# A change to a kernel

A Trainium2 kernel in raw Bass. Each change is traced through the code before it is run; then its result is given, and at the end why.

## The inputs

From the reference program:

~~~python
kernel_name = 'mk_decoder_postln_d2_seqx_r8_5cd9e2'
~~~

The reference program's inputs, by name, type and shape:

~~~text
x: float32 [32, 64, 128]
ctx_1024: float32 [32, 64, 128]
L0_attn_ln1_g: float32 [128]
L0_attn_ln1_b: float32 [128]
L0_attn_ln2_g: float32 [128]
L0_attn_ln2_b: float32 [128]
L0_attn_W1: float32 [128, 512]
L0_attn_b1: float32 [512]
L0_attn_W2: float32 [512, 128]
L0_attn_b2: float32 [128]
L0_xattn_Wq: float32 [128, 128]
L0_xattn_bq: float32 [128]
L0_xattn_Wk: float32 [128, 128]
L0_xattn_bk: float32 [128]
L0_xattn_Wv: float32 [128, 128]
L0_xattn_bv: float32 [128]
L0_xattn_Wo: float32 [128, 128]
L0_xattn_bo: float32 [128]
L0_ffn_wg: float32 [128, 8]
L0_ffn_w1: float32 [8, 128, 512]
L0_ffn_b1: float32 [8, 512]
L0_ffn_w2: float32 [8, 512, 128]
L0_ffn_b2: float32 [8, 128]
L1_attn_W_write: float32 [128, 128]
L1_attn_W_read: float32 [128, 128]
L1_attn_decay: float32 []
L1_attn_log_alpha: float32 []
L1_xattn_w: float32 [128]
L1_xattn_u: float32 [128]
L1_ffn_attention_mask: float32 [4, 1, 512, 512]
L1_ffn_position_ids: int32 [4, 512]
L1_ffn_router_w: float32 [128, 1]
L1_ffn_router_b: float32 [1]
L1_ffn_wq: float32 [128, 128]
L1_ffn_wk: float32 [128, 128]
L1_ffn_wv: float32 [128, 128]
L1_ffn_wo: float32 [128, 128]
L1_ffn_w1: float32 [128, 512]
L1_ffn_w2: float32 [512, 128]
L1_ffn_ln1: float32 [128]
L1_ffn_ln2: float32 [128]
~~~

## The kernel

This version passes the check below. Parts that the changes do not touch are left out, as marked.

~~~python
from contextlib import ExitStack
import numpy as np
import concourse.bass as bass
from concourse import mybir
F32 = mybir.dt.float32
BF16 = mybir.dt.bfloat16
I32 = mybir.dt.int32
ALU = mybir.AluOpType
ACT = mybir.ActivationFunctionType
AX = mybir.AxisListType.X
B, S, D = 32, 64, 128
T = B * S
P = 128
NT = T // P
NQ = NT // 4
H, HD = 16, 8
F = 512
FC = F // P
E, TOPK = 8, 2
CAP = TOPK * ((T + E - 1) // E)
CT = CAP // P
LN_EPS = 1e-5
RMS_EPS = 1e-6
NEG = -1e30
KEEP = int(0.125 * S)
NSEL = KEEP - 1
BPS = P // KEEP
NS = B // BPS
BT = NT // NS
VW = 2 * (HD + 1)
def constants():
# ... lines 32 to 52 left out
    c["row_index"] = np.tile(p[None, :], (P, 1))
    c["decay_steps"] = np.maximum(p[None, :] - 1 - p[:, None], 0)
    c["causal"] = same & (p[None, :] > p[:, None]) & (pos[:, None] > 0)
    c["steps"] = np.tile(np.maximum(k - 1.0, 0.0)[None], (P, 8))
    c["carry"] = np.tile((k > 0)[None], (P, 8))
# ... lines 58 to 67 left out
    at, cols = {}, []
# ... lines 69 to 73 left out
        at[name] = (n, a.shape[1])
# ... lines 75 to 78 left out
def build(nc, io):
    with ExitStack() as ctx:
# ... lines 81 to 84 left out
        x_tok = sb("x_tok", [NT, D])
        x_side = sb("x_side", [NT, D])
        work = sb("work", [NT, D])
        xT0 = sb("xT0", [T + 1])
        xT = xT0[:, 1:T + 1]
        ctxT = sb("ctxT", [T])
        q_diag = sb("q_diag", [NT, 2, P])
        k_comp = sb("k_comp", [NT, 2, S])
        v_pair = sb("v_pair", [B, H // 2, VW])
        k_heads = sb("k_heads", [2, 2, 8, S])
        probs = sb("probs", [2, H * S])
        probsT = sb("probsT", [2, H * S])
# ... lines 97 to 102 left out
        stats = sb("stats", [NT, 6])
        mv = sb("mv", [NT, 2])
# ... lines 105 to 111 left out
        rows = sb("rows", [8, D])
# ... lines 113 to 120 left out
        mw1 = sb("mw1", [E, F])
        mw2 = sb("mw2", [E, FC, D])
# ... lines 123 to 127 left out
        wcomb = sb("wcomb", [4 * P])
        decay = sb("decay", [P])
        seq_mask = sb("seq_mask", [3, P])
        pos_i = sb("pos_i", [NT], I32)
        w_pos = sb("w_pos", [2, NT])
        fqkv = sb("fqkv", [3 * D])
        wqkv = sb("wqkv", [3 * D])
        fwo = sb("fwo", [D])
        fw1 = sb("fw1", [F])
        fw2 = sb("fw2", [FC, D])
        slot_x0 = sb("slot_x0", [NS, D])
        slot_x = sb("slot_x", [NS, D])
        slot_wp = sb("slot_wp", [2 * NS])
        slot_mask = sb("slot_mask", [NS, S])
# ... lines 142 to 158 left out
        def fetched(k, t):
            return x_side[:, t] if k == 0 else k_comp[:, t].rearrange("p g s -> p (g s)")
        with_b2 = routing[:, :].rearrange("p (t d) -> p t d", d=D)
        def route(name, n):
            return routing[:, ROUTE[name]:ROUTE[name] + n]
        def sel(t):
            return mw1[:, t // 4, (t % 4) * P:(t % 4 + 1) * P]
        def selT(t):
            return mw1[:, 4 + t // 4, (t % 4) * P:(t % 4 + 1) * P]
        def rope_z(g, which, half):
# ... lines 169 to 175 stand in the diff
            return hT[:, q % 2, i]
        def con_at(name):
            a, n = CONST_AT[name]
            return con[:, a:a + n]
        ident = con_at("ident")
        COL = {"bq": 0, "bk": 2, "b1": 4, "u": 8, "w": 9, "ln1": 10, "ln2": 11, "router": 12, "decay": 13,
               "log_alpha": 14, "router_b": 15, "half_alpha": 16, "log_gamma": 17, "ed": 18, "eg": 19, "t": 20, "t2": 21, "t3": 22, "bq_scaled": 23}
        def col(name, n=1):
            return cols[:, COL[name]:COL[name] + n]
        bank = ctx.enter_context(nc.psum_tensor("bank", [P, 8, 512], F32))
# ... lines 186 to 199 left out
        def names(stage, *what):
            return {n: sem(f"{stage}_{n}") for n in what}
        class Chain:
            def __init__(self, eng, s):
                self.eng, self.s, self.n = eng, s, 0
            def mark(self, ins):
                self.n += 1
                ins.then_inc(self.s, 1)
                return self.n
            def wait(self, n):
                self.eng.wait_ge(self.s, n)
            def __call__(self, ins):
                self.wait(self.mark(ins))
        def end_stage(eng, n):
            eng.drain().then_inc(stage_end, 1)
            eng.wait_ge(stage_end, 4 * n)
        ATT = ("spread", "scores", "shifted", "exp", "transposed", "evacuated", "weighted", "taken", "seeded", "max", "pad")
        att = {s: names(s, *(ATT if s == "cross" else ATT[:-2])) for s in ("self", "cross", "slots")}
# ... lines 218 to 225 stand in the diff
        s_kv, s_q, s_v_free, s_k_free, s_q_free = (sem(n) for n in ("s_kv", "s_q", "s_v_free", "s_k_free", "s_q_free"))
        s_oT, s_oTs, s_wo = sem("s_oT"), sem("s_oTs"), sem("s_wo")
        s_r = names("route", "logits", "chosen", "ranks", "gap", "exp", "slots", "hot", "found")
        s_moe = names("experts", "zeroed", "stored", "turned", "xT", "out")
# ... lines 230 to 237 stand in the diff
        def head_view(ap):
            return ap.rearrange("p (h k) -> p h k", k=S)
        def o_view(i):
            return bank[:, 6 + i % 2, 0:H * (HD + 1)].rearrange("p (h e) -> p h e", e=HD + 1)
        def att_spread(pool, s, n, before=None, after=None):
            hm = con_at("head_of_row")[:, None, :, None].to_broadcast([P, 2, 8, S])
            for i in range(n):
                if before:
                    before(i)
                if i >= 2:
                    pool.wait_ge(s["scores"], i - 1)
# ... lines 249 to 252 left out
        def att_pe(pe, s, n, mask_lhs, mask_of, seed, have_q=None, have_v=None):
            def scores(i):
# ... lines 255 to 266 left out
                last.then_inc(s["scores"], 1)
            def turn(i):
                pe.wait_ge(s["exp"], i + 1)
# ... lines 270 to 275 left out
            def weigh(i):
                if have_v:
                    have_v(i)
                pe.wait_ge(s["evacuated"], i + 1)
                if i >= 2:
                    pe.wait_ge(s["taken"], i - 1)
                for b in (0, 1):
                    for hp in range(H // 2):
                        at = hp * P + b * S
                        last = nc.tensor.matmul(bank[b * S:(b + 1) * S, 6 + i % 2, hp * VW:(hp + 1) * VW],
                                                probsT[:, i % 2, at:at + S], v_pair[:, 2 * i + b, hp],
                                                start=True, stop=True)
                last.then_inc(s["weighted"], 1)
# ... lines 289 to 318 left out
        def att_dve(dve, s, n, pad, link, also=None):
            def step(i, j):
# ... lines 321 to 354 left out
                if j is not None:
                    link.wait(have_r)
                    nc.vector.tensor_tensor(work[:, j].rearrange("p (h d) -> p h d", d=HD), o_view(j)[:, :, 0:HD],
                                            r[:, :, None].to_broadcast([P, H, HD]), ALU.mult).then_inc(s["taken"], 1)
            for i in range(n + 3):
                step(i if i < n else None, i - 3 if i >= 3 else None)
        def ln_stats(s, t):
            def f(link):
                link(nc.vector.bn_stats(stats[:, t], work[:, t]))
                nc.vector.bn_aggr(mv[:, t], stats[:, t]).then_inc(s["stats"], 1)
            return f
        def ln_apply(dve, s, t, out):
            dve.wait_ge(s["rstd"], s["quads"] + t // 4 + 1)
            return nc.vector.tensor_scalar(out, work[:, t], mv[:, t, 0:1], rstd[:, t:t + 1], ALU.subtract, ALU.mult)
        def ln_dve(dve, s, link, head, tail, lag=8):
            summed, told = {}, {}
            for t in range(NT + lag):
                if t < NT:
                    summed[t] = link.mark(head(t))
                if 1 <= t <= NT:
                    link.wait(summed[t - 1])
                    told[t - 1] = link.mark(nc.vector.bn_stats(stats[:, t - 1], work[:, t - 1]))
                if 2 <= t <= NT + 1:
                    link.wait(told[t - 2])
                    nc.vector.bn_aggr(mv[:, t - 2], stats[:, t - 2]).then_inc(s["stats"], 1)
                if t >= lag:
                    tail(t - lag)
        def rstd_of(pool, s, q, link, eps=LN_EPS):
            t = 4 * q
            pool.wait_ge(s["stats"], s["tiles"] + t + 4)
            link(nc.gpsimd.tensor_scalar(var_e[:, t:t + 4], mv[:, t:t + 4, 1], eps, None, ALU.add))
            nc.gpsimd.tensor_tensor(rstd[:, t:t + 4], var_e[:, t:t + 4], neg_half[:, t:t + 4], ALU.pow).then_inc(s["rstd"], 1)
        def ln_pool(pool, s, link, eps=LN_EPS):
# ... lines 388 to 396 stand in the diff
                last = nc.tensor.transpose(bank[:, bk, j * P:(j + 1) * P], src[:, t], ident)
# ... lines 398 to 404 stand in the diff
                 (mw2[:, :, :, :], "mw2"), (mb1[:, :, :], "mb1"), (mb2[:, :, :], "mb2"),
                 (wcomb[:, 0:2 * P], "w_read_write"), (seq_mask[:, :, :], "seq_mask"), (pos_i[:, :], "pos"),
                 (fqkv[:, :], "fqkv"), (fwo[:, :], "L1_ffn_wo"), (fw1[:, :], "L1_ffn_w1"), (fw2[:, :, :], "fw2"))
        N_W = len(LOADS) + 1
        AHEAD = 4
        CON_FIRST = sum(CONST_AT["head_of_row"])
        @block.sync
        def _(sp):
            sp.dma_start(con[:, 0:CON_FIRST], io["const"][:, 0:CON_FIRST]).then_inc(s_con, 16)
            for q in range(NQ):
                sp.dma_start(k_comp[:, 4 * q:4 * q + 4], io["k_self"][:, 4 * q:4 * q + 4]).then_inc(s_k_in[q], 16)
                sp.dma_start(v_rows[:, 512 * q:512 * (q + 1)], io["v_self"][:, 512 * q:512 * (q + 1)]).then_inc(s_v_in[q], 16)
            sp.dma_start(x_tok[:, :, :], io["x"]).then_inc(s_x, 16)
# ... lines 418 to 421 left out
            sp.dma_start(choice_rows[0:TOPK * T, :].rearrange("(n p) d -> p n d", p=P),
                         hT[:, 0, 0, None, 0:D].to_broadcast([P, TOPK * NT, D])).then_inc(s_moe["zeroed"], 16)
            sp.wait_ge(s_w, 16 * N_W)
            sp.wait_ge(s_x, 16)
            for q in range(NQ):
                sp.wait_ge(ln["ln4"]["y"], ln["ln4"]["tiles"] + 4 * q + 4)
                sp.dma_start(token_rows[q * 512:(q + 1) * 512, :].rearrange("(n p) d -> p n d", p=P),
                             x_tok[:, 4 * q:4 * q + 4]).then_inc(s_moe["stored"], 16)
# ... lines 430 to 432 left out
            for q in range(NQ):
                for k, dst in ((0, x_side[:, 4 * q:4 * q + 4]), (1, k_comp[:, 4 * q:4 * q + 4].rearrange("p t g s -> p t (g s)"))):
                    at = k * T + q * 512
                    sp.dma_start(dst, choice_rows[at:at + 512, :].rearrange("(n p) d -> p n d", p=P)).then_inc(s_fetch[q], 16)
            for q in range(NQ):
                sp.wait_ge(ln["ln8"]["y"], ln["ln8"]["tiles"] + 4 * q + 4)
# ... lines 439 to 442 left out
        def _(pool):
            link = Chain(pool, s_pool)
            tt, ts = nc.gpsimd.tensor_tensor, nc.gpsimd.tensor_scalar
# ... lines 446 to 476 left out
            for q in range(NQ):
                pool.wait_ge(ln["ln3"]["y"], ln["ln3"]["tiles"] + 4 * q + 4)
# ... lines 479 to 492 left out
            pool.wait_ge(s_r["slots"], 1)
            for e in range(AHEAD):
                fetch(e)
            for e in range(E):
                pool.wait_ge(s_moe["out"], e + 1)
                for j in range(CT):
                    at = e * CT + j
                    nc.gpsimd.indirect_dma_start(
                        out=choice_rows[:, :], out_offset=bass.IndirectOffsetOnAxis(ap=place[:, 1, at:at + 1], axis=0),
# ... lines 502 to 518 stand in the diff
                tt(slot_s[:, 4:6], slot_s[:, 2:4], neg_half[:, 0:2], ALU.pow).then_inc(s_slot["rms"], 1)
            rms(1)
            pool.wait_ge(s_slot["keys"], 1)
            att_spread(pool, att["slots"], NS)
            rms(2)
            ln_pool(pool, ln["ln8"], link)
            end_stage(pool, 1)
        @block.tensor
        def _(pe):
            mm, tr = nc.tensor.matmul, nc.tensor.transpose
            def cols4(bk, j, n=P):
                return bank[:, bk, j * n:(j + 1) * n]
# ... lines 531 to 535 left out
            pe.wait_ge(att["self"]["taken"], NT)
            pe.wait_ge(s_w, 16 * N_W)
            for q in range(NQ + 1):
                if q < NQ:
                    ln_pe(pe, ln["ln1"], q, x_side)
                    pe.wait_ge(ln["ln1"]["yT_out"], q + 1)
# ... lines 542 to 563 left out
            def keys_values(q):
# ... lines 565 to 568 left out
                for j in range(8):
                    at = (8 * q + j) * S
# ... lines 571 to 606 left out
                        pe.wait_ge(ln["ln4"]["stats"], ln["ln4"]["tiles"] + 4 * (u - 1))
# ... lines 608 to 627 left out
            last.then_inc(s_r["found"], 1)
            tr(bank[:, 3, 0:P], wcomb[:, P:2 * P], ident).then_inc(s_lin["w"], 1)
            pe.wait_ge(s_lin["w_sb"], 1)
            mm(bank[:, 2, 0:P], wcomb[:, 0:P], wcomb[:, 2 * P:3 * P], start=True, stop=True).then_inc(s_lin["w"], 1)
            pe.wait_ge(s_lin["w_sb"], 2)
            def turn_in(e):
                pe.wait_ge(s_moe_in[e], 16 * CT)
                if e >= 2:
                    pe.wait_ge(s_moe["xT"], e - 1)
# ... lines 637 to 640 left out
            for e in range(E + 1):
                if e < E:
                    pe.wait_ge(s_moe["xT"], e + 1)
                    for f in range(FC):
                        if e >= 1:
                            pe.wait_ge(s_mhT, FC * (e - 1) + f + 1)
                        mm(bank[:, f], mw1[:, e, f * P:(f + 1) * P], probs[:, e % 2, 0:512], start=True, stop=True)                            .then_inc(s_mh, 1)
                if e == 0:
                    turn_in(1)
                if e >= 1:
# ... lines 651 to 653 left out
                        pe.wait_ge(s_moe["out"], v - 1)
                    for j in range(4):
                        for f in range(FC):
                            last = mm(cols4(4 + v % 2, j), hT[:, v % 2, f, j * P:(j + 1) * P], mw2[:, v, f],
                                      start=f == 0, stop=f == FC - 1)
# ... lines 659 to 741 stand in the diff
                    last = tr(cols4(bk, j), sel(4 * q + j), ident)
                last.then_inc(s_sel["turned"], 1)
            pe.wait_ge(s_slot["hn"], 1)
            pe.wait_ge(s_sel["selT"], NQ)
            for g in range(NS):
# ... lines 747 to 765 left out
            pe.wait_ge(att["slots"]["taken"], NS)
# ... lines 767 to 783 left out
            for g in range(NS):
                for f in range(FC):
                    at = 1024 + f * 256 + g * P
# ... lines 787 to 796 left out
        def _(act):
            link = Chain(act, s_act)
            A, cp = nc.scalar.activation, nc.scalar.copy
# ... lines 800 to 833 left out
            for q in range(NQ):
                if q < NQ:
                    act.wait_ge(s_oT, q + 1)
                    if q >= 2:
                        act.wait_ge(s_wo, 4 * (q - 1))
                    cp(probsT[:, q % 2, 0:512], bank[:, q % 2]).then_inc(s_oTs, 1)
            for q in range(NQ):
                ln_act(act, ln["ln4"], q)
            act.wait_ge(s_r["gap"], 1)
# ... lines 843 to 848 stand in the diff
            A(decay[:, :], con_at("decay_steps"), ACT.Exp, scale=col("log_gamma")).then_inc(s_lin["consts"], 1)
            act.wait_ge(s_lin["w"], 1)
            cp(wcomb[:, 2 * P:3 * P], bank[:, 3, 0:P]).then_inc(s_lin["w_sb"], 1)
            act.wait_ge(s_lin["w"], 2)
            cp(wcomb[:, 3 * P:4 * P], bank[:, 2, 0:P]).then_inc(s_lin["w_sb"], 1)
            def input_out(e):
# ... lines 855 to 857 left out
                cp(probs[:, e % 2, 0:512], bank[:, 6 + e % 2]).then_inc(s_moe["xT"], 1)
            input_out(0)
            for e in range(E):
                if e >= 2:
                    act.wait_ge(s_mo, e - 1)
                for f in range(FC):
                    act.wait_ge(s_mh, FC * e + f + 1)
# ... lines 865 to 906 stand in the diff
            cp(hT_flat[:, 256:512], bank[:, 0, 0:256]).then_inc(s_slot["act"], 1)
            act.wait_ge(s_slot["pe"], 2)
            cp(hT_flat[:, 512:768].rearrange("p (g n) -> p g n", g=NS), bank[:, 1:3, 2 * D:3 * D]).then_inc(s_slot["act"], 1)
            act.wait_ge(s_slot["pe"], 3)
            cp(q_diag[:, 0:NS].rearrange("p t g n -> p (t g n)"), bank[:, 3])
            cp(k_comp[:, 0:NS].rearrange("p t g n -> p (t g n)"), bank[:, 4, 0:256]).then_inc(s_slot["keys"], 1)
            att_act(act, att["slots"], NS, False, None)
            act.wait_ge(s_slot["pe"], 4)
            cp(hT_flat[:, 0:256], bank[:, 7, 0:256]).then_inc(s_slot["act"], 1)
            act.wait_ge(s_slot["pe"], 6)
            cp(hT_flat[:, 256:512], bank[:, 0, 0:256]).then_inc(s_slot["act"], 1)
            act.wait_ge(s_slot["pe"], 7)
            A(hT_flat[:, 1024:2048], bank[:, 1:3, :].rearrange("p a n -> p (a n)"), ACT.Gelu_apprx_tanh).then_inc(s_slot["act"], 1)
            end_stage(act, 1)
        @block.vector
        def _(dve):
            link = Chain(dve, s_dve)
            tt, ts, stt, cp = nc.vector.tensor_tensor, nc.vector.tensor_scalar, nc.vector.scalar_tensor_tensor, nc.vector.tensor_copy
            dve.wait_ge(s_con, 16)
            cp(ident_bf[:, :], ident).then_inc(s_setup, 1)
            a = CONST_AT["band"][0]
            cp(mask_bf[:, :, :].rearrange("p a n -> p (a n)"), con[:, a:a + 2 * S]).then_inc(s_setup, 1)
# ... lines 929 to 942 left out
            s1, summed, told, centred = ln["ln1"], {}, {}, {}
# ... lines 944 to 976 left out
            def told_quad(s, q, summed):
                tiles = range(4 * q, 4 * q + 4)
# ... lines 979 to 985 left out
            def sum_quad(q):
                tiles = range(4 * q, 4 * q + 4)
# ... lines 988 to 993 left out
            def second_norm(q, centred):
                tiles = range(4 * q, 4 * q + 4)
# ... lines 996 to 1024 left out
            def head(t):
                dve.wait_ge(s_wo, 4 * (t // 4) + 4)
                dve.wait_ge(s_side, NQ + t // 4 + 1)
                return tt(work[:, t], bank[:, 2 + (t // 4) % 2, (t % 4) * P:(t % 4 + 1) * P], x_side[:, t], ALU.add)
            def tail(t):
                ln_apply(dve, ln["ln4"], t, x_tok[:, t]).then_inc(ln["ln4"]["y"], 1)
# ... lines 1031 to 1058 left out
            tot, run, at = route("tot", 256), route("run", 256), route("at", 256)
# ... lines 1060 to 1068 left out
            rank, valid = route("eq", n), route("logits", n)
# ... lines 1070 to 1079 left out
            told = inside[:, 3:5].rearrange("p a (n j c) -> p (a n) j c", j=CT, c=2)
            link(ts(told[:, :, :, 0], by_tile(1), con_at("row"), None, ALU.mult))
            link(tt(told[:, :, :, 1], by_tile(1), con_at("tile_from_1")[:, :, None].to_broadcast([P, n, CT]), ALU.mult))
            link.wait(have_row)
            for c in range(n // 8):
# ... lines 1085 to 1089 left out
                last.then_inc(s_r["hot"], 1)
# ... lines 1091 to 1094 left out
            dve.wait_ge(s_r["found"], 1)
# ... lines 1096 to 1098 left out
            link(stt(own, a, 0.0, con_at("spare"), ALU.is_lt, ALU.mult))
            link(tt(late, late, a, ALU.add))
            link(ts(place[:, 0], late, 0.0, None, ALU.max))
            tt(place[:, 1], own, a, ALU.add).then_inc(s_r["slots"], 1)
            dve.wait_ge(s_lin["consts"], 1)
            link(ts(col("half_alpha"), col("t3"), 0.5, None, ALU.mult))
# ... lines 1105 to 1201 stand in the diff
                    last = stt(scrap(g + 4 * (src is slot_x)), src[:, g], 1.0, src[:, g], ALU.mult, ALU.mult,
                               accum_out=slot_s[:, g:g + 1])
                last.then_inc(s_slot["squares"], 1)
            def scaled(src, n):
                dve.wait_ge(s_slot["rms"], n)
# ... lines 1207 to 1215 stand in the diff
            for g in range(NS):
                link(ts(ang[:, g], con_at("inv_freq"), slot_wp[:, 2 * g + 1:2 * g + 2], None, ALU.mult))
            link(ts(k, ang, float(1 / (2 * np.pi)), 12582912.0, ALU.mult, ALU.add))
            link(ts(k, k, -12582912.0, None, ALU.add))
            link(stt(ang, k, -6.28125, ang, ALU.mult, ALU.add))
# ... lines 1221 to 1223 left out
            ts(k, k, -1.0, float(np.pi / 2), ALU.mult, ALU.add).then_inc(s_slot["angle"], 1)
# ... lines 1225 to 1260 left out
            def head(t):
                dve.wait_ge(s_sel["back"], t // 4 + 1)
                return stt(work[:, t], x_tok[:, t], ge[:, t:t + 1], bank[:, 4 + t // 4, (t % 4) * P:(t % 4 + 1) * P], ALU.mult, ALU.add)
            def tail(t):
                ln_apply(dve, s, t, x_tok[:, t]).then_inc(s["y"], 1)
            ln_dve(dve, s, link, head, tail)
            end_stage(dve, 1)
def lay_out(i):
# ... lines 1269 to 1276 left out
    a["rows"] = np.tile(np.stack([f(n) for n in ("L0_attn_ln1_g", "L0_attn_ln1_b", "L0_attn_ln2_g", "L0_attn_ln2_b",
# ... lines 1278 to 1316 left out
~~~

## The check

Each version is built for the chip and then run in the instruction-level simulator with its race detector on. The run must end, and the outputs must be finite and agree with the reference within bounds. A version can fail by a data race, a semaphore race, a deadlock, NaN or inf, wrong values, a read of memory that it has not written, or a refusal by the build. The simulator fills memory that was never written with NaN and refuses most reads of bytes that still belong to an earlier tile.

## Change 1, to the kernel above

~~~diff
--- before.py
+++ after.py
@@ -169,7 +169,12 @@
             at = 3072 + g * 512 + which * 256 + half * P
             return hT_flat[:, at:at + P]
         def scrap(i):
-            return probsT[:, :, :].rearrange("p a n -> p (a n)")[:, i * P:(i + 1) * P]
+            return mw2[:, i // 4, i % 4]
+        k_flat = k_heads[:, :, :, :, :].rearrange("p a g h k -> p (a g h k)")
+        def masked(q):
+            return k_flat[:, (q % 2) * 512:(q % 2 + 1) * 512]
+        def values_sb(q):
+            return k_flat[:, 1024 + (q % 2) * 512:1024 + (q % 2 + 1) * 512]
         def seqs(ap):
             return ap.rearrange("p (b s) -> p b s", s=S)
         def rec_b(q, i):
@@ -218,8 +223,11 @@
         LNS = ("stats", "rstd", "y", "yT", "yT_out")
         norm_sems = names("norm", *LNS)
         ln = {s: {**norm_sems, "tiles": NT * i, "quads": NQ * i}
-              for i, s in enumerate(("ln1", "ln3", "ln4", "ln5", "ln6", "ln7", "ln8"))}
+              for i, s in enumerate(("ln1", "ln3", "ln4", "ln5", "ln8"))}
         ln["ln2"] = {**names("norm2", "stats", "rstd"), "tiles": 0, "quads": 0}
+        for s in ("ln6", "ln7"):
+            ln[s] = {**names(s, *LNS), "tiles": 0, "quads": 0}
+        ln["ln5"]["banks"], ln["ln6"]["banks"], ln["ln7"]["banks"] = (3,), (4,), (5,)
         s_h, s_hT, s_o = (sem(n) for n in ("ffn_h", "ffn_hT", "ffn_out"))
         s_mh, s_mhT, s_mo = (sem(n) for n in ("moe_h", "moe_hT", "moe_out"))
         s_side = sem("s_side")
@@ -230,8 +238,8 @@
         s_moe_in = [sem(f"moe_in{e}") for e in range(E)]
         s_moe_st = [sem(f"moe_placed{i}") for i in (0, 1)]
         s_fetch = [sem(f"moe_fetched{i}") for i in range(4)]
-        s_lin = names("lin", "w", "w_sb", "consts", "one_plus", "scores", "masked", "v", "v_sb", "read", "taken")
-        s_rec = names("rec", "ready", "rates", "exp", "ekv", "sum", "tok", "taken")
+        s_lin = names("lin", "w", "w_sb", "consts", "one_plus", "scores", "masked", "v", "v_sb", "read", "taken", "gated", "added")
+        s_rec = names("rec", "ready", "rates", "exp", "ekv", "sum", "tok", "taken", "scan")
         s_sel = names("sel", "weights", "wcol", "rows", "ranked", "sel", "half", "half_sb", "gathered", "turned", "selT", "back")
         s_slot = names("slot", "squares", "rms", "hn", "pe", "act", "angle", "trig", "rope", "keys", "values")
         block = ctx.enter_context(nc.Block())
@@ -388,9 +396,10 @@
             for q in range(NQ):
                 rstd_of(pool, s, q, link, eps)
         def ln_pe(pe, s, quad, src):
-            bk = 6 + quad % 2
-            if s["quads"] + quad >= 2:
-                pe.wait_ge(s["yT_out"], s["quads"] + quad - 1)
+            banks = s.get("banks", (6, 7))
+            bk = banks[quad % len(banks)]
+            if s["quads"] + quad >= len(banks):
+                pe.wait_ge(s["yT_out"], s["quads"] + quad + 1 - len(banks))
             for j in range(4):
                 t = 4 * quad + j
                 pe.wait_ge(s["y"], s["tiles"] + t + 1)
@@ -398,7 +407,8 @@
             last.then_inc(s["yT"], 1)
         def ln_act(act, s, quad):
             act.wait_ge(s["yT"], s["quads"] + quad + 1)
-            nc.scalar.copy(xT[:, quad * 512:(quad + 1) * 512], bank[:, 6 + quad % 2, :]).then_inc(s["yT_out"], 1)
+            banks = s.get("banks", (6, 7))
+            nc.scalar.copy(xT[:, quad * 512:(quad + 1) * 512], bank[:, banks[quad % len(banks)], :]).then_inc(s["yT_out"], 1)
         LOADS = ((rows[:, :, :], "rows"), (cols[:, 0:16], "cols"), (aw1[:, :], "L0_attn_W1"),
                  (aw2[:, :, :], "L0_attn_W2"), (wq[:, :], "wq"), (wk[:, :], "wk"), (wv[:, :], "wv"),
                  (wo[:, :], "wo"), (wg[:, :], "L0_ffn_wg"), (ctxT[:, :], "ctxT"), (mw1[:, :, :], "mw1"),
@@ -502,17 +512,27 @@
                         in_=expert_y(e)[:, j], in_offset=None).then_inc(s_moe_st[e % 2], 16)
                 if e + AHEAD < E:
                     fetch(e + AHEAD)
-            ln_pool(pool, ln["ln5"], link)
-            ln_pool(pool, ln["ln6"], link, LN_EPS / 4)
-            for q in range(NQ):
-                if q >= 2:
-                    pool.wait_ge(s_rec["sum"], q - 1)
-                pool.wait_ge(s_rec["exp"], q + 1)
-                tt(seqs(rec_b(q, 1))[:, :, 2:S], seqs(rec_b(q, 0))[:, :, 1:S - 1],
-                   seqs(ctxT[:, q * 512:(q + 1) * 512])[:, :, 1:S - 1], ALU.mult).then_inc(s_rec["ekv"], 1)
-                if q >= 1:
-                    rstd_of(pool, ln["ln7"], q - 1, link)
-            rstd_of(pool, ln["ln7"], NQ - 1, link)
+            def add_first(q):
+                pool.wait_ge(s_lin["gated"], q + 1)
+                side = x_side[:, 4 * q:4 * q + 4]
+                tt(side, side, x_tok[:, 4 * q:4 * q + 4], ALU.add).then_inc(s_lin["added"], 1)
+            add_first(0)
+            for w in range(NQ + 2):
+                if w < NQ:
+                    rstd_of(pool, ln["ln5"], w, link)
+                if w + 1 < NQ:
+                    add_first(w + 1)
+                q = w - 1
+                if 0 <= q < NQ:
+                    rstd_of(pool, ln["ln6"], q, link, LN_EPS / 4)
+                if w >= 2:
+                    rstd_of(pool, ln["ln7"], w - 2, link)
+                if 0 <= q < NQ:
+                    if q >= 2:
+                        pool.wait_ge(s_rec["sum"], q - 1)
+                    pool.wait_ge(s_rec["exp"], q + 1)
+                    tt(seqs(rec_b(q, 1))[:, :, 2:S], seqs(rec_b(q, 0))[:, :, 1:S - 1],
+                       seqs(ctxT[:, q * 512:(q + 1) * 512])[:, :, 1:S - 1], ALU.mult).then_inc(s_rec["ekv"], 1)
             def rms(n):
                 pool.wait_ge(s_slot["squares"], n)
                 link(ts(slot_s[:, 2:4], slot_s[:, 0:2], 1.0 / D, RMS_EPS, ALU.mult, ALU.add))
@@ -659,83 +679,83 @@
                         if j == 2 and e + 1 < E:
                             turn_in(e + 1)
                     last.then_inc(s_mo, 1)
-            for q in range(NQ):
-                ln_pe(pe, ln["ln5"], q, x_tok)
-            for q in range(NQ + 2):
+            for w in range(NQ + 3):
+                q = w - 3
+                if q >= 0:
+                    pe.wait_ge(ln["ln7"]["yT_out"], q + 1)
+                    if q >= 1:
+                        pe.wait_ge(s_sel["wcol"], q)
+                    for t in range(4 * q, 4 * q + 4):
+                        last = mm(bank[:, 6, t:t + 1], xT[:, t * P:(t + 1) * P], col("router"), start=True, stop=True)
+                    last.then_inc(s_sel["weights"], 1)
+                    pe.wait_ge(s_sel["wcol"], q + 1)
+                    if q >= 1:
+                        pe.wait_ge(s_sel["ranked"], 4 * q)
+                    for j in range(4):
+                        last = tr(cols4(7, j), w_pos[:, 0, 4 * q + j:4 * q + j + 1].to_broadcast([P, P]), ident)
+                    last.then_inc(s_sel["rows"], 1)
+                q = w - 2
+                if 0 <= q < NQ:
+                    pe.wait_ge(s_rec["sum"], q + 1)
+                    if w <= NQ:
+                        pe.wait_ge(s_lin["masked"], w)
+                    for j in range(4):
+                        last = tr(cols4(0, j), probsT[:, q % 2, j * P:(j + 1) * P], ident)
+                    last.then_inc(s_rec["tok"], 1)
+                q = w
                 if q < NQ:
+                    ln_pe(pe, ln["ln5"], q, x_tok)
                     if q >= 2:
-                        pe.wait_ge(s_lin["masked"], q - 1)
-                        pe.wait_ge(s_lin["v_sb"], q - 1)
+                        pe.wait_ge(s_rec["taken"], q - 1)
+                    if q >= 1:
+                        pe.wait_ge(s_lin["masked"], q)
+                        pe.wait_ge(s_lin["v_sb"], q)
                     pe.wait_ge(ln["ln5"]["yT_out"], ln["ln5"]["quads"] + q + 1)
                     for j in range(4):
                         at = (4 * q + j) * P
-                        last = mm(cols4(q % 2, j), xT0[:, at:at + P], xT[:, at:at + P], start=True, stop=True)
+                        last = mm(cols4(0, j), xT0[:, at:at + P], xT[:, at:at + P], start=True, stop=True)
                     last.then_inc(s_lin["scores"], 1)
                     for j in range(4):
                         at = (4 * q + j) * P
-                        last = mm(cols4(2 + q % 2, j), xT[:, at:at + P], wcomb[:, 3 * P:4 * P], start=True, stop=True)
+                        last = mm(cols4(1, j), xT[:, at:at + P], wcomb[:, 3 * P:4 * P], start=True, stop=True)
                     last.then_inc(s_lin["v"], 1)
-                if 1 <= q <= NQ:
-                    u = q - 1
-                    pe.wait_ge(s_lin["masked"], u + 1)
-                    pe.wait_ge(s_lin["v_sb"], u + 1)
-                    if u >= 2:
-                        pe.wait_ge(s_lin["taken"], 4 * (u - 1))
+                    pe.wait_ge(s_lin["masked"], q + 1)
+                    pe.wait_ge(s_lin["v_sb"], q + 1)
+                    if q >= 1:
+                        pe.wait_ge(s_lin["taken"], q)
                     for j in range(4):
-                        mm(cols4(4 + u % 2, j), probs[:, u % 2, j * P:(j + 1) * P], probsT[:, u % 2, j * P:(j + 1) * P],
-                           start=True, stop=True).then_inc(s_lin["read"], 1)
-                if q >= 2:
-                    ln_pe(pe, ln["ln6"], q - 2, x_tok)
+                        last = mm(cols4(2, j), masked(q)[:, j * P:(j + 1) * P], values_sb(q)[:, j * P:(j + 1) * P],
+                                  start=True, stop=True)
+                    last.then_inc(s_lin["read"], 1)
+                if 1 <= w <= NQ:
+                    ln_pe(pe, ln["ln6"], w - 1, x_tok)
+                if 2 <= w <= NQ + 1:
+                    ln_pe(pe, ln["ln7"], w - 2, x_tok)
             for q in range(NQ + 1):
                 if q < NQ:
-                    pe.wait_ge(s_rec["sum"], q + 1)
-                    if q >= 2:
-                        pe.wait_ge(s_rec["taken"], q - 1)
-                    for j in range(4):
-                        last = tr(cols4(q % 2, j), probsT[:, q % 2, j * P:(j + 1) * P], ident)
-                    last.then_inc(s_rec["tok"], 1)
-                if q >= 1:
-                    ln_pe(pe, ln["ln7"], q - 1, x_tok)
-            pe.wait_ge(s_rec["taken"], NQ)
-            for t in range(NT):
-                if t % 4 == 0:
-                    pe.wait_ge(ln["ln7"]["yT_out"], ln["ln7"]["quads"] + t // 4 + 1)
-                last = mm(bank[:, 0, t:t + 1], xT[:, t * P:(t + 1) * P], col("router"), start=True, stop=True)
-            last.then_inc(s_sel["weights"], 1)
-            pe.wait_ge(s_sel["wcol"], 1)
-            for q in range(NQ):
-                if q >= 2:
-                    pe.wait_ge(s_sel["ranked"], 4 * (q - 1))
-                for j in range(4):
-                    t = 4 * q + j
-                    last = tr(cols4(1 + q % 2, j), w_pos[:, 0, t:t + 1].to_broadcast([P, P]), ident)
-                last.then_inc(s_sel["rows"], 1)
-            for t in range(NT):
-                g, i = t // BT, t % BT
-                pe.wait_ge(s_sel["sel"], t + 1)
-                mm(bank[:, 3, g * P:(g + 1) * P], sel(t), x_tok[:, t], start=i == 0, stop=i == BT - 1)
-            for t in range(NT):
-                g, i = t // BT, t % BT
-                mm(bank[:, 4, 2 * g:2 * g + 2], sel(t), w_pos[:, :, t], start=i == 0, stop=i == BT - 1)
-            for q in range(NQ + 1):
-                if q < NQ:
+                    for t in range(4 * q, 4 * q + 4):
+                        g, i = t // BT, t % BT
+                        pe.wait_ge(s_sel["sel"], t + 1)
+                        mm(bank[:, 3, g * P:(g + 1) * P], sel(t), x_tok[:, t], start=i == 0, stop=i == BT - 1)
+                    for t in range(4 * q, 4 * q + 4):
+                        g, i = t // BT, t % BT
+                        mm(bank[:, 4, 2 * g:2 * g + 2], sel(t), w_pos[:, :, t], start=i == 0, stop=i == BT - 1)
                     if q >= 2:
                         pe.wait_ge(s_sel["half_sb"], q - 1)
                     for j in range(4):
                         t = 4 * q + j
-                        last = mm(cols4(5 + q % 2, j), seq_mask[:, min(t, 2)], sel(t), start=True, stop=True)
+                        last = mm(cols4(1 + q % 2, j), seq_mask[:, min(t, 2)], sel(t), start=True, stop=True)
                     last.then_inc(s_sel["half"], 1)
                 if q >= 1:
                     pe.wait_ge(s_sel["half_sb"], q)
                     for j in range(4):
                         t = 4 * (q - 1) + j
                         g, i = t // BT, t % BT
-                        last = mm(bank[:, 7, g * P:(g + 1) * P], probs[:, (q - 1) % 2, j * P:(j + 1) * P], sel(t),
+                        last = mm(bank[:, 0, g * P:(g + 1) * P], probs[:, (q - 1) % 2, j * P:(j + 1) * P], sel(t),
                                   start=i == 0, stop=i == BT - 1)
             last.then_inc(s_sel["gathered"], 1)
-            pe.wait_ge(s_sel["ranked"], NT)
-            for q in range(NQ):
-                bk = (0, 1, 2, 0)[q]
+            for q in range(NQ):
+                bk = (5, 6, 7, 5)[q]
                 if q == 3:
                     pe.wait_ge(s_sel["selT"], 1)
                 for j in range(4):
@@ -843,6 +863,8 @@
             A(route("e", NT), route("e", NT), ACT.Exp).then_inc(s_r["exp"], 1)
             link(A(col("t"), col("decay"), ACT.Exp, scale=-1.0))
             A(col("t3"), col("log_alpha"), ACT.Exp).then_inc(s_lin["consts"], 1)
+            A(col("ed"), col("w"), ACT.Exp, scale=-1.0)
+            A(col("eg"), col("w"), ACT.Exp).then_inc(s_rec["rates"], 1)
             act.wait_ge(s_lin["one_plus"], 1)
             link(A(col("log_gamma"), col("t2"), ACT.Ln))
             link(nc.scalar.mul(col("log_gamma"), col("log_gamma"), -1.0))
@@ -865,42 +887,49 @@
                     A(hT[:, e % 2, f], bank[:, f], ACT.Relu, bias=mb1[:, e, f:f + 1]).then_inc(s_mhT, 1)
                 if e + 1 < E:
                     input_out(e + 1)
-            for q in range(NQ):
-                ln_act(act, ln["ln5"], q)
-            for q in range(NQ + 2):
+            def gate(q):
+                act.wait_ge(s_fetch[q], 32)
+                for t in range(4 * q, 4 * q + 4):
+                    A(fetched(0, t), fetched(0, t), ACT.Copy, scale=route("m0", NT)[:, t:t + 1])
+                    last = A(fetched(1, t), fetched(1, t), ACT.Copy, scale=route("m1", NT)[:, t:t + 1])
+                last.then_inc(s_lin["gated"], 1)
+            act.wait_ge(s_r["slots"], 1)
+            gate(0)
+            for w in range(NQ + 2):
+                if w + 1 < NQ:
+                    gate(w + 1)
+                q = w - 2
+                if q >= 0:
+                    act.wait_ge(s_rec["tok"], q + 1)
+                    cp(work[:, 4 * q:4 * q + 4].rearrange("p t d -> p (t d)"), bank[:, 0]).then_inc(s_rec["taken"], 1)
+                q = w
                 if q < NQ:
+                    ln_act(act, ln["ln5"], q)
                     act.wait_ge(s_lin["v"], q + 1)
                     if q >= 2:
-                        act.wait_ge(s_lin["read"], 4 * (q - 1))
-                    cp(probsT[:, q % 2, 0:512], bank[:, 2 + q % 2]).then_inc(s_lin["v_sb"], 1)
-                if q >= 2:
-                    ln_act(act, ln["ln6"], q - 2)
-            act.wait_ge(s_rec["ready"], 1)
-            A(col("ed"), col("w"), ACT.Exp, scale=-1.0)
-            A(col("eg"), col("w"), ACT.Exp).then_inc(s_rec["rates"], 1)
-            for q in range(NQ + 1):
-                if q < NQ:
+                        act.wait_ge(s_lin["read"], q - 1)
+                    cp(values_sb(q), bank[:, 1]).then_inc(s_lin["v_sb"], 1)
+                q = w - 1
+                if 0 <= q < NQ:
+                    ln_act(act, ln["ln6"], q)
                     k = xT[:, q * 512:(q + 1) * 512]
-                    act.wait_ge(ln["ln6"]["yT_out"], ln["ln6"]["quads"] + q + 1)
+                    act.wait_ge(ln["ln6"]["yT_out"], q + 1)
+                    act.wait_ge(s_rec["ready"], 1)
                     if q >= 2:
                         act.wait_ge(s_rec["sum"], q - 1)
+                    A(seqs(rec_b(q, 2))[:, :, 2:S], seqs(k)[:, :, 1:S - 1], ACT.Exp, scale=-1.0).then_inc(s_rec["scan"], 1)
                     A(rec_b(q, 0), k, ACT.Exp)
-                    A(seqs(rec_b(q, 2))[:, :, 2:S], seqs(k)[:, :, 1:S - 1], ACT.Exp, scale=-1.0)
                     A(rec_b(q, 3), k, ACT.Exp, bias=col("u")).then_inc(s_rec["exp"], 1)
-                if q >= 1:
-                    u = q - 1
-                    act.wait_ge(s_rec["tok"], u + 1)
-                    cp(work[:, 4 * u:4 * u + 4].rearrange("p t d -> p (t d)"), bank[:, u % 2]).then_inc(s_rec["taken"], 1)
-            for q in range(NQ):
-                ln_act(act, ln["ln7"], q)
+                if w >= 2:
+                    ln_act(act, ln["ln7"], w - 2)
             for q in range(NQ):
                 act.wait_ge(s_sel["half"], q + 1)
                 if q >= 2:
                     act.wait_ge(s_sel["half"], q + 1)
-                cp(probs[:, q % 2, 0:512], bank[:, 5 + q % 2]).then_inc(s_sel["half_sb"], 1)
+                cp(probs[:, q % 2, 0:512], bank[:, 1 + q % 2]).then_inc(s_sel["half_sb"], 1)
             for q in range(NQ):
                 act.wait_ge(s_sel["turned"], q + 1)
-                cp(mw1[:, 4 + q, :], bank[:, (0, 1, 2, 0)[q]]).then_inc(s_sel["selT"], 1)
+                cp(mw1[:, 4 + q, :], bank[:, (5, 6, 7, 5)[q]]).then_inc(s_sel["selT"], 1)
             act.wait_ge(s_slot["angle"], 1)
             A(slot_trig[:, :, :, :], slot_angle[:, :, :, :], ACT.Sin).then_inc(s_slot["trig"], 1)
             act.wait_ge(s_slot["pe"], 1)
@@ -1105,97 +1134,121 @@
             ts(col("t2"), col("t"), 1.0, None, ALU.add).then_inc(s_lin["one_plus"], 1)
             dve.wait_ge(s_lin["consts"], 2)
             link(tt(decay[:, :], decay[:, :], con_at("causal"), ALU.mult))
-            s = ln["ln5"]
+            dve.wait_ge(s_rec["rates"], 1)
+            ed, eg = probsT[:, 0, 512:1024], probsT[:, 1, 512:1024]
+            ts(ed, con_at("carry"), col("ed"), None, ALU.mult)
+            ts(eg, con_at("carry"), col("eg"), None, ALU.mult)
+            ts(wqkv[:, 0:D], fqkv[:, 0:D], col("ln1"), HD ** -0.5, ALU.mult, ALU.mult)
+            ts(wqkv[:, D:3 * D], fqkv[:, D:3 * D], col("ln1"), None, ALU.mult)
+            ts(fw1[:, :], fw1[:, :], col("ln2"), None, ALU.mult)
+            link(cp(w_pos[:, 1], pos_i[:, :]))
             for e in range(E):
                 dve.wait_ge(s_mo, e + 1)
                 if e >= 2:
                     dve.wait_ge(s_moe_st[e % 2], 16 * CT * (e // 2))
                 tt(expert_y(e), bank[:, 4 + e % 2].rearrange("p (t d) -> p t d", d=D),
                    mb2[:, e:e + 1].to_broadcast([P, 4, D]), ALU.add).then_inc(s_moe["out"], 1)
-            def head(t):
-                dve.wait_ge(s_fetch[t // 4], 32)
-                link(stt(work[:, t], fetched(0, t), route("m0", NT)[:, t:t + 1], x_tok[:, t], ALU.mult, ALU.add))
-                return stt(work[:, t], fetched(1, t), route("m1", NT)[:, t:t + 1], work[:, t], ALU.mult, ALU.add)
-            def tail(t):
-                ln_apply(dve, s, t, x_tok[:, t]).then_inc(s["y"], 1)
-            ln_dve(dve, s, link, head, tail)
-            s = ln["ln6"]
-            for q in range(NQ + 2):
-                if q < NQ:
-                    dve.wait_ge(s_lin["scores"], q + 1)
-                    if q >= 2:
-                        dve.wait_ge(s_lin["read"], 4 * (q - 1))
-                    tt(probs[:, q % 2, 0:512].rearrange("p (t n) -> p t n", n=P), bank[:, q % 2].rearrange("p (t n) -> p t n", n=P),
-                       decay[:, None, :].to_broadcast([P, 4, P]), ALU.mult).then_inc(s_lin["masked"], 1)
-                if 1 <= q <= NQ:
-                    for t in range(4 * q - 4, 4 * q):
-                        dve.wait_ge(s_lin["read"], 4 * q)
-                        stt(work[:, t], bank[:, 4 + (q - 1) % 2, (t % 4) * P:(t % 4 + 1) * P], col("half_alpha"), x_tok[:, t],
-                            ALU.mult, ALU.add).then_inc(s_lin["taken"], 1)
-                        dve.wait_ge(s_lin["taken"], t + 1)
-                        ln_stats(s, t)(link)
-                if q >= 2:
-                    for t in range(4 * q - 8, 4 * q - 4):
-                        ln_apply(dve, s, t, x_tok[:, t]).then_inc(s["y"], 1)
-            s = ln["ln7"]
             for j in (0, 1):
                 for i in (1, 2):
                     last = nc.vector.memset(seqs(rec_b(j, i))[:, :, 0:2], 0.0)
             last.then_inc(s_rec["ready"], 1)
-            dve.wait_ge(s_rec["rates"], 1)
-            ed, eg = probsT[:, 0, 512:1024], probsT[:, 1, 512:1024]
-            link(ts(ed, con_at("carry"), col("ed"), None, ALU.mult))
-            link(ts(eg, con_at("carry"), col("eg"), None, ALU.mult))
-            for q in range(NQ + 2):
-                if q < NQ:
-                    a, bb, m = probs[:, q % 2, 0:512], probs[:, q % 2, 512:1024], probsT[:, q % 2, 0:512]
-                    c = ctxT[:, q * 512:(q + 1) * 512]
-                    dve.wait_ge(s_rec["exp"], q + 1)
-                    link(nc.vector.tensor_tensor_scan(bb, eg, rec_b(q, 2), 0.0, ALU.mult, ALU.add))
-                    dve.wait_ge(s_rec["ekv"], q + 1)
-                    link(nc.vector.tensor_tensor_scan(a, ed, rec_b(q, 1), 0.0, ALU.mult, ALU.add))
-                    link(tt(bb, bb, c, ALU.mult))
-                    link(tt(bb, bb, con_at("steps"), ALU.add))
-                    link(tt(bb, bb, rec_b(q, 3), ALU.mult))
-                    link(tt(bb, bb, a, ALU.add))
-                    if q >= 2:
-                        dve.wait_ge(s_rec["tok"], q - 1)
-                    tt(m, bb, xT[:, q * 512:(q + 1) * 512], ALU.add).then_inc(s_rec["sum"], 1)
-                if 1 <= q <= NQ:
-                    dve.wait_ge(s_rec["taken"], q)
-                    for t in range(4 * q - 4, 4 * q):
-                        ln_stats(s, t)(link)
+            def quad(ap, q):
+                return ap[:, 4 * q:4 * q + 4]
+            def told(s, q, n=None):
+                if n:
+                    link.wait(n)
+                marks = [link.mark(nc.vector.bn_stats(stats[:, t], work[:, t])) for t in range(4 * q, 4 * q + 4)]
+                for t in range(4 * q, 4 * q + 4):
+                    link.wait(marks[t % 4])
+                    nc.vector.bn_aggr(mv[:, t], stats[:, t]).then_inc(s["stats"], 1)
+            def norm(s, q):
+                for t in range(4 * q, 4 * q + 4):
+                    ln_apply(dve, s, t, x_tok[:, t]).then_inc(s["y"], 1)
+            def experts_sum(q):
+                dve.wait_ge(s_lin["added"], q + 1)
+                dve.wait_ge(s_lin["gated"], q + 1)
+                told(ln["ln5"], q, link.mark(tt(quad(work, q), quad(x_side, q), quad(k_comp, q).rearrange("p t g s -> p t (g s)"),
+                                                ALU.add)))
+            def mask_scores(q):
+                dve.wait_ge(s_lin["scores"], q + 1)
                 if q >= 2:
-                    for t in range(4 * q - 8, 4 * q - 4):
-                        ln_apply(dve, s, t, x_tok[:, t]).then_inc(s["y"], 1)
-            cp(w_pos[:, 1], pos_i[:, :])
-            dve.wait_ge(s_sel["weights"], 1)
-            ts(w_pos[:, 0], bank[:, 0, 0:NT], col("router_b"), None, ALU.add).then_inc(s_sel["wcol"], 1)
-            dve.wait_ge(s_sel["wcol"], 1)
+                    dve.wait_ge(s_lin["read"], q - 1)
+                tt(masked(q).rearrange("p (t n) -> p t n", n=P), bank[:, 0].rearrange("p (t n) -> p t n", n=P),
+                   decay[:, None, :].to_broadcast([P, 4, P]), ALU.mult).then_inc(s_lin["masked"], 1)
+            def add_reads(q):
+                dve.wait_ge(s_lin["read"], q + 1)
+                stt(quad(work, q), bank[:, 2].rearrange("p (t n) -> p t n", n=P), col("half_alpha"), quad(x_tok, q),
+                    ALU.mult, ALU.add).then_inc(s_lin["taken"], 1)
+                dve.wait_ge(s_lin["taken"], q + 1)
+                told(ln["ln6"], q)
+            def recurrence(q):
+                a, bb, m = probs[:, q % 2, 0:512], probs[:, q % 2, 512:1024], probsT[:, q % 2, 0:512]
+                c = ctxT[:, q * 512:(q + 1) * 512]
+                dve.wait_ge(s_rec["scan"], q + 1)
+                link(nc.vector.tensor_tensor_scan(bb, eg, rec_b(q, 2), 0.0, ALU.mult, ALU.add))
+                have_b = link.mark(tt(bb, bb, c, ALU.mult))
+                dve.wait_ge(s_rec["ekv"], q + 1)
+                have_a = link.mark(nc.vector.tensor_tensor_scan(a, ed, rec_b(q, 1), 0.0, ALU.mult, ALU.add))
+                link.wait(have_b)
+                link(tt(bb, bb, con_at("steps"), ALU.add))
+                link(tt(bb, bb, rec_b(q, 3), ALU.mult))
+                link.wait(have_a)
+                link(tt(bb, bb, a, ALU.add))
+                if q >= 2:
+                    dve.wait_ge(s_rec["tok"], q - 1)
+                tt(m, bb, xT[:, q * 512:(q + 1) * 512], ALU.add).then_inc(s_rec["sum"], 1)
             gt, tie, ge = route("gt", NT), route("tie", NT), route("ge", NT)
-            for t in range(NT):
-                dve.wait_ge(s_sel["rows"], t // 4 + 1)
-                if t >= 5:
-                    dve.wait_ge(s_sel["ranked"], t - 4)
-                row = bank[:, 1 + (t // 4) % 2, (t % 4) * P:(t % 4 + 1) * P]
-                for n, op, m, o in ((0, ALU.is_gt, "same_seq", gt), (1, ALU.is_equal, "same_seq_before", tie), (2, ALU.is_ge, "same_seq", ge)):
-                    last = stt(scrap((t % 5) * 3 + n), row, w_pos[:, 0, t:t + 1], con_at(m), op, ALU.mult, accum_out=o[:, t:t + 1])
-                last.then_inc(s_sel["ranked"], 1)
-            dve.wait_ge(s_sel["ranked"], NT)
-            link(tt(gt, gt, tie, ALU.add))
-            link(ts(tie, gt, float(NSEL), None, ALU.is_lt))
-            link(tt(gt, gt, con_at("slot_base"), ALU.add))
-            link(tt(gt, gt, tie, ALU.mult))
-            link(ts(gt, gt, -1.0, None, ALU.add))
-            link(ts(ge, ge, float(NSEL), 1.0, ALU.is_gt, ALU.add))
-            for t in range(NT):
-                ts(sel(t), con_at("row_index"), gt[:, t:t + 1], None, ALU.is_equal).then_inc(s_sel["sel"], 1)
+            def weigh(q):
+                dve.wait_ge(s_sel["weights"], q + 1)
+                ts(w_pos[:, 0, 4 * q:4 * q + 4], bank[:, 6, 4 * q:4 * q + 4], col("router_b"), None, ALU.add).then_inc(s_sel["wcol"], 1)
+            def rank(q):
+                dve.wait_ge(s_sel["wcol"], q + 1)
+                dve.wait_ge(s_sel["rows"], q + 1)
+                for t in range(4 * q, 4 * q + 4):
+                    if t >= 10:
+                        dve.wait_ge(s_sel["ranked"], t - 9)
+                    row = bank[:, 7, (t % 4) * P:(t % 4 + 1) * P]
+                    for n, op, m, o in ((0, ALU.is_gt, "same_seq", gt), (1, ALU.is_equal, "same_seq_before", tie), (2, ALU.is_ge, "same_seq", ge)):
+                        last = stt(scrap((t % 10) * 3 + n), row, w_pos[:, 0, t:t + 1], con_at(m), op, ALU.mult, accum_out=o[:, t:t + 1])
+                    last.then_inc(s_sel["ranked"], 1)
+                dve.wait_ge(s_sel["ranked"], 4 * q + 4)
+                r = slice(4 * q, 4 * q + 4)
+                link(tt(gt[:, r], gt[:, r], tie[:, r], ALU.add))
+                link(ts(tie[:, r], gt[:, r], float(NSEL), None, ALU.is_lt))
+                link(tt(gt[:, r], gt[:, r], con_at("slot_base")[:, r], ALU.add))
+                link(tt(gt[:, r], gt[:, r], tie[:, r], ALU.mult))
+                link(ts(ge[:, r], ge[:, r], float(NSEL), 1.0, ALU.is_gt, ALU.add))
+                link(ts(gt[:, r], gt[:, r], -1.0, None, ALU.add))
+                for t in range(4 * q, 4 * q + 4):
+                    ts(sel(t), con_at("row_index"), gt[:, t:t + 1], None, ALU.is_equal).then_inc(s_sel["sel"], 1)
+            for w in range(NQ + 3):
+                if w < NQ:
+                    experts_sum(w)
+                if w >= 3:
+                    weigh(w - 3)
+                if 2 <= w < NQ + 2:
+                    recurrence(w - 2)
+                if w < NQ:
+                    norm(ln["ln5"], w)
+                if w >= 3:
+                    rank(w - 3)
+                if 1 <= w <= NQ:
+                    add_reads(w - 1)
+                if 2 <= w < NQ + 2:
+                    dve.wait_ge(s_rec["taken"], w - 1)
+                    told(ln["ln7"], w - 2)
+                if w < NQ:
+                    mask_scores(w)
+                if 1 <= w <= NQ:
+                    norm(ln["ln6"], w - 1)
+                if 2 <= w < NQ + 2:
+                    norm(ln["ln7"], w - 2)
             dve.wait_ge(s_sel["gathered"], 1)
             cp(slot_x0[:, :, :].rearrange("p g d -> p (g d)"), bank[:, 3, 0:NS * D])
             cp(slot_wp[:, :], bank[:, 4, 0:2 * NS])
             for b in (0, 1):
                 r = slice(64 * b, 64 * b + 64)
-                tt(slot_mask[r], bank[r, 7, 0:NS * P].rearrange("p (g b k) -> p g b k", b=2, k=S)[:, :, b],
+                tt(slot_mask[r], bank[r, 0, 0:NS * P].rearrange("p (g b k) -> p g b k", b=2, k=S)[:, :, b],
                    con_at("slot_block")[r, None, :].to_broadcast([64, NS, S]), ALU.add)
             def squares_of(src):
                 for g in range(NS):
@@ -1207,9 +1260,6 @@
                 for g in range(NS):
                     last = ts(hT_flat[:, g * P:(g + 1) * P], src[:, g], slot_s[:, 4 + g:5 + g], None, ALU.mult)
                 last.then_inc(s_slot["hn"], 1)
-            ts(wqkv[:, 0:D], fqkv[:, 0:D], col("ln1"), HD ** -0.5, ALU.mult, ALU.mult)
-            ts(wqkv[:, D:3 * D], fqkv[:, D:3 * D], col("ln1"), None, ALU.mult)
-            link(ts(fw1[:, :], fw1[:, :], col("ln2"), None, ALU.mult))
             squares_of(slot_x0)
             link(nc.vector.memset(hT_flat[:, 3072:4096], 0.0))
             ang, k = slot_angle[:, 0], slot_angle[:, 1]
~~~

### Trace

1. Hunks in order.
   - `scrap` moves from probsT to mw2. `masked` and `values_sb` split k_heads into 2 x 512 plus 2 x 512 columns.
   - ln6 and ln7 get their own semaphores. ln5, ln6 and ln7 use banks 3, 4 and 5.
   - New semaphores: `gated`, `added`, `scan`.
   - `ln_pe` and `ln_act` take a bank list.
   - Pool: `add_first`, with the rstd work interleaved by w.
   - PE: one loop over w in 0..6, then a merged gather (banks 3, 4, 1/2, 0) and turns in banks 5, 6, 7, 5.
   - ACT: rates exponentials earlier; `gate`; one loop over w in 0..5.
   - DVE: wqkv, fw1, w_pos[:, 1], ed and eg prepared early; stages interleaved; slot mask read from bank 0.
   - Last hunk: the wqkv/fw1 `ts` group and its `link` are removed from before `squares_of(slot_x0)`.

2. Semaphore counts. The enumeration gives ln5 tiles 48 and quads 12, and ln8 tiles 64. ln6 and ln7 start at 0. `ln_pe` for ln5 q=0 waits for yT_out >= 12, which is the twelve earlier evacuations. ln6 q=0 has no wait, and q=1 waits for 1. The counts agree.

3. Does the interleaving deadlock?
   - w=0: Pool `add_first(0)` needs gated 1, which ACT `gate(0)` gives. DVE `experts_sum(0)` gives stats, Pool gives rstd, DVE `norm` gives y, PE transposes to bank 3, and ACT copies. PE then does scores and v, and waits masked 1 (DVE) and v_sb 1 (ACT).
   - w=3: PE takes ln7 yT_out 1 (ACT end of w=2), emits weights 1, and waits wcol 1. DVE gives it in `weigh(0)`, which stands before `recurrence(1)`. PE emits rows 1, then waits sum 2, which `recurrence(1)` gives before `rank(0)`. `recurrence(1)` needs ekv 2, last in Pool w=2, and exp 2, given by ACT w=2. No circle.
   - w=6: PE waits wcol 3, ln7 yT_out 4, then wcol 4 and ranked 12, all from DVE w=6 or earlier. It terminates.

4. Bank 0 alternates scores and tok. At w=2, tok(0) waits masked 2 and scores(2) waits rec taken 1. At w=5, tok(3) has no masked wait; does ACT still read tok(2)? sum 4 follows DVE's `wait_ge(s_rec["taken"], w - 1)` = 3 at w=4, so ACT has finished. Bank 2 is guarded by lin taken, bank 6 by wcol, bank 7 by ranked 4q.

5. xT shift: scores(q) read column 512q-1 of xT, in the quad that ACT later overwrites with ln6(q-1). ACT at the same w first waits `s_lin["v"], q + 1`, and v follows scores on PE, whose matmuls complete in order. Ordered.

6. Moved buffers. scrap index tops at 9*3+2 = 29, so mw2[:, 7, 1], inside E=8. `t >= 10` waits ranked t-9, which covers slot reuse. Expert reads of mw2 end before s_mo 8, which DVE awaits. k_heads has 2048 columns, so the four halves fit. Whether `expert_y` lies there is left out; gate's s_fetch wait comes after the fetch, and the sync lines before the fetch are left out. The writer of m0 is also left out, while `gate` waits slots 1.

7. x_side and work. `add_first` reads x_tok before `norm(ln5)` overwrites it, because `experts_sum` waits added w+1. `add_reads` reads x_tok written by `norm(ln5)` on the same engine; read q+1 comes from PE, which waited y. ACT writes work after tok, which follows sum, which follows `norm(ln6)` on DVE. These are ordered.

8. Early DVE preparation: `ts(ed...)`, `ts(eg...)` and the rest end in `link(cp(w_pos[:, 1], ...))`. VectorE is a strict FIFO, and the last instruction's completion covers the earlier ones, as with `last.then_inc` elsewhere. ed and eg are safe to read afterwards.

9. Gather: bank 3 and bank 4 groups g=0 and g=1 run one after the other (t 0..7, then 8..15), so a later start clears only bits of a finished group. Bank 0's group follows the same order. Banks 5, 6 and 7 are free once sel 16 and ln7 yT_out 4 have been awaited.

10. The removed block. The old DVE sequence was `cp(slot_x0...)`, `cp(slot_wp...)`, two `tt(slot_mask[r]...)`, two wqkv `ts`, then `link(ts(fw1...))`, then `squares_of(slot_x0)`. That `link` incremented s_dve and waited, so slot_x0 had landed before the squares. Is there another wait now?
    - After the `s_sel["gathered"]` wait come `cp(slot_x0...)`, `cp(slot_wp...)` and the two mask `tt`, none with an increment.
    - `squares_of` and `scaled` are only definitions there. `squares_of`'s body opens with `for g in range(NS)` and goes straight to `stt(scrap(...), src[:, g], 1.0, src[:, g], ...)`.
    - The call `squares_of(slot_x0)` now follows directly. The next `link`, on the memset of hT_flat, comes after the read.

11. Does the FIFO order close it? The Trainium skill states that VectorE's drain does not make a same-engine read-after-write safe and that a semaphore is needed. It also says one intervening op removed the stale read on silicon, and three stand between here, so values may well be right. That is a measurement, though, not an ordering. This kernel places an explicit wait on such pairs even with other ops between: `ln_dve` waits `summed[t - 1]` after another tile's head, and `recurrence` waits have_b and have_a. A race detector sees slot_x0 written and read with no completion wait between. slot_wp is read only after the later `link`, so it stays covered.

12. Weighing. Waits, banks and buffer reuse in the new pipeline close as far as the lines are printed; among the left-out lines are those for expert_y, m0 and the sync lines before the fetch. The one open place is slot_x0: its copy out of bank 3 is followed by a VectorE read with no semaphore, because the moved `link` took the wait along. This holds on every schedule. The forecast is a data race on slot_x0, reported before any output comparison.

Verdict before the run: it fails with a data race (chance of passing: 7 in 100).

### Result

The version failed with a data race.

~~~text
RaceCondition: Single-core race (core 0)
READ(slot_x0) without proper synchronization with prior op WRITE(slot_x0) which is DVE instruction #850, but this READ is only synchronized with DVE instructions through #849.
Prior Instruction I-5088 : DVE TensorCopy wait:S[sel_gathered]>=1 out=[dt.float32@slot_x0_set:[[256, 128], [1, 256]]] in=[dt.float32@bank_set+1536:[[4096, 128], [1, 256]]] 
Current Instruction I-5092 : DVE TensorScalarPtr out=[dt.float32@mw2_set:[[4096, 128], [1, 128]], dt.float32@slot_s_set:[[8, 128], [1, 1]]] in=[dt.float32@slot_x0_set:[[256, 128], [1, 128]], 1, dt.float32@slot_x0_set:[[256, 128], [1, 128]]] op0=AluOpType.mult reverse0=False op1=AluOpType.mult reverse1=False apply_transpose=False is_tensor_scalar_addr=False is_scalar_tensor_tensor=True is_tensor_tensor_scan=False negate_second_output=False 
~~~

## Trying a fix

Step 10 found this fault. WRITE(slot_x0), DVE #850 (I-5088), is the copy from bank 3; I-5092 is the first square, synchronized only through #849. The copy needs a completion wait before the squares read it; slot_wp is covered by the memset's later link.

~~~diff
--- before.py
+++ after.py
@@ -1245,5 +1245,5 @@
                     norm(ln["ln7"], w - 2)
             dve.wait_ge(s_sel["gathered"], 1)
-            cp(slot_x0[:, :, :].rearrange("p g d -> p (g d)"), bank[:, 3, 0:NS * D])
+            link(cp(slot_x0[:, :, :].rearrange("p g d -> p (g d)"), bank[:, 3, 0:NS * D]))
             cp(slot_wp[:, :], bank[:, 4, 0:2 * NS])
             for b in (0, 1):
~~~

The link makes VectorE wait for the copy's own s_dve increment before the squares read slot_x0. Chain counts its increments itself, so later links stay consistent, and the copy depends on nothing that follows, so no deadlock arises. The remaining risk is a second fault that the early stop hid, in the gather, the turns or the slot layer, where several lines are left out. Chance of passing: 86 in 100.

The patched version passed the check.

The passing run confirms that the copy's missing completion wait was the fault, and that no second one stood behind it in the simulator; the patched version was not run on a chip. The patch cures the fault and keeps the whole change. The slot_wp copy and both slot_mask `tt` now wait for the slot_x0 copy. A `link` on the second `tt` would likely serve too.

## Why change 1 failed

Before the change, `link(ts(fw1[:, :], fw1[:, :], col("ln2"), None, ALU.mult))` marked a later VectorE instruction and waited on it, which covered the copy.

The deciding rule is on the Trainium skill's VectorE page: the drain between two instructions does not by itself make a same-engine read-after-write safe, and AWS's compiler treats such a pair as needing a semaphore. The race detector asks for a completion wait too. By that page's held-instruction model, the second `tt` starts at partition 64 after operands starting at 0, so it waits for every earlier Vector instruction. On a chip the values were likely right (not run).

The trace in hindsight. Steps 10 and 11 decided it.

Step 3 is false in "wcol 3, ln7 yT_out 4, then wcol 4 and ranked 12, all from DVE w=6 or earlier": `yT_out` is incremented by ACT in `ln_act`, and its fourth increment for ln7 comes in ACT's w=5. The absence of a circle still holds.

The patched version keeps the whole pipeline and passed, which settles for the simulator the waits, bank reuse, x_side and m0 doubts of steps 2 to 9. Step 6 rested on left-out lines for `expert_y`, the fetch and m0, and said so. The trace named no second fault.

To carry over. When a block of independent work is moved away, check whether its final `link` was also the completion wait for earlier unmarked writes on that engine that the next instructions read.
